# A change to a kernel

A Trainium2 kernel in raw Bass. Each change is traced through the code before it is run; then its result is given, and at the end why.

## The kernel

This version passes the check below. Parts that the changes do not touch are left out, as marked.

~~~python
import struct
from contextlib import ExitStack
import concourse.bass as bass
from concourse import mybir
F32 = mybir.dt.float32
BF16 = mybir.dt.bfloat16
U16 = mybir.dt.uint16
U32 = mybir.dt.uint32
I32 = mybir.dt.int32
ALU = mybir.AluOpType
ACT = mybir.ActivationFunctionType
AX = mybir.AxisListType
P = 128
B, C, H, W = 4, 128, 32, 32
N = H * W
TILES = B * N // P
HEADS, HD = 8, 16
# ... lines 18 to 31 left out
        for sem in self.sems:
# ... lines 33 to 35 left out
class Chain:
    def __init__(self, eng, sem, base=0):
        self.eng, self.sem, self.base, self.n = eng, sem, base, 0
    def __call__(self, ins):
        self.n += 1
        ins.then_inc(self.sem, 1)
        self.eng.wait_ge(self.sem, self.base + self.n)
def hold(eng, sem, value, held):
    eng.wait_ge(sem, value)
    eng.sem_inc(held, 1)
def flat(ap):
    return ap.rearrange("p a b -> p (a b)")
def at(t, i):
    if len(t.shape) == 3:
        return t[:, bass.ds(i, 1), :].rearrange("p o n -> p (o n)")
    return t[:, bass.ds(i, 1), :, :].rearrange("p o a n -> p (o a) n")
class Machine:
    def __init__(self, nc, ctx, ins):
        self.nc, self.ctx, self.ins = nc, ctx, ins
        self.xc = self.sb("x_channels", [P, B, N], F32)
        self.tt = self.xc[:].rearrange("p b (t c) -> p (b t) c", c=C)
        self.xnT = self.sb("normalised_channels", [P, B, N], F32)
        self.ident = self.sb("ident", [P, P], F32)
        self.identb = self.sb("identb", [P, P], BF16)
# ... lines 60 to 65 stand in the diff
    def psum(self, name, shape, ctx):
        return ctx.enter_context(self.nc.psum_tensor(f"{name}_bank", shape, F32))
    def sem(self, name, ctx):
        return ctx.semaphore(name)
def make_identities(m):
    nc = m.nc
    with Stage(nc) as ctx:
        zeroed, made, loaded = (m.sem(f"i_{x}", ctx) for x in ("zeroed", "made", "loaded"))
        block = ctx.enter_context(nc.Block())
        @block.sync
        def _(sp):
            sp.dma_start(m.xc[:], m.ins["x"].rearrange("b c h w -> c b (h w)")).then_inc(loaded, 16)
            sp.wait_ge(loaded, 16)
        @block.gpsimd
        def _(pool):
            pool.memset(m.ident[:], 0.0).then_inc(zeroed, 1)
            pool.memset(m.identb[:], 0.0).then_inc(zeroed, 1)
            pool.wait_ge(zeroed, 2)
            for one in (m.ident, m.identb):
                pool.affine_select(out=one[:], in_=one[:], compare_op=ALU.not_equal, fill=1.0, base=0,
                                   pattern=[[-1, P]], channel_multiplier=1).then_inc(made, 1)
            pool.wait_ge(made, 2)
def group_norm(m, name, out_of, eps=1e-5):
    nc = m.nc
    with Stage(nc) as ctx:
        sb = lambda n, s, dt=F32: m.sb(f"{name}_{n}", s, dt, ctx)
        group, stats, mv, moments = sb("group", [P, P]), sb("stats", [P, B * 2, 6]), sb("mv", [P, B, 2]), sb("moments", [P, 2, B])
        gm, rstd, tmp, epsb = sb("gm", [P, 2, B]), sb("rstd", [P, B]), sb("tmp", [P, B]), sb("eps", [P, 1])
        ps = m.psum(f"{name}_ps", [P, 2 * B], ctx)
        loaded, ready, summed, rooted, dve_step = (m.sem(f"{name}_{x}", ctx) for x in ("loaded", "ready", "summed", "rooted", "dve"))
        block = ctx.enter_context(nc.Block())
        @block.sync
        def _(sp):
            sp.dma_start(group[:], m.ins["c_group"]).then_inc(loaded, 16)
        @block.tensor
        def _(pe):
            pe.wait_ge(loaded, 16)
            pe.wait_ge(ready, 1)
            pe.matmul(ps[:], group[:], flat(moments[:]), start=True, stop=True).then_inc(summed, 1)
        @block.scalar
        def _(act):
            act.wait_ge(ready, 2)
            act.activation(tmp[:], rstd[:], ACT.Sqrt, bias=epsb[:]).then_inc(rooted, 1)
        @block.vector
        def _(dve):
# ... lines 111 to 121 left out
            dve.tensor_tensor(moments[:, 1, :], mv[:, :, 1], tmp[:], ALU.add).then_inc(ready, 1)
# ... lines 123 to 125 left out
            dve.tensor_tensor(rstd[:], gm[:, 1, :], tmp[:], ALU.subtract).then_inc(ready, 1)
            dve.wait_ge(rooted, 1)
            step(dve.reciprocal(rstd[:], tmp[:]))
            for b in range(B):
                src, dst = out_of(b)
                last = dve.tensor_scalar(dst, src, gm[:, 0, b:b + 1], rstd[:, b:b + 1], ALU.subtract, ALU.mult)
            step(last)
def token_norm(m, name, keep=None, collected=None, eps=1e-5):
    nc = m.nc
    G = 4
# ... lines 136 to 170 stand in the diff
                        add_experts(g)
                    tiles = range(g * G, (g + 1) * G)
                    for t in tiles:
                        dve.bn_stats(stats[:, t, :], m.tt[:, t, :]).then_inc(spread, 1)
                    dve.wait_ge(spread, G * (g + 1))
                    for t in tiles:
                        last = dve.bn_aggr(mv[:, t, :], stats[:, t, :])
                    last.then_inc(ready, 1)
                if g >= 1:
                    before = slice((g - 1) * G, g * G)
                    dve.wait_ge(rooted, g)
                    dve.wait_ge(ready, g)
                    step(dve.reciprocal(rstd[:, before], root[:, before]))
                    for t in range(before.start, before.stop):
                        dve.tensor_scalar(xn[:, t, :], m.tt[:, t, :], mv[:, t, 0:1], rstd[:, t:t + 1], ALU.subtract, ALU.mult).then_inc(normed, 1)
        @block.scalar
        def _(act):
            for g in range(GROUPS + 1):
                if g < GROUPS:
                    act.wait_ge(ready, g + 1)
                    act.activation(root[:, g * G:(g + 1) * G], mv[:, g * G:(g + 1) * G, 1], ACT.Sqrt, bias=epsb[:]).then_inc(rooted, 1)
                if g >= 1:
                    act.wait_ge(turned, g)
                    act.activation(m.xnT[:].rearrange("p b n -> p (b n)")[:, (g - 1) * G * P:g * G * P], ps[(g - 1) % 2][:], ACT.Copy).then_inc(taken, 1)
            act.wait_ge(taken, GROUPS)
        @block.tensor
        def _(pe):
            for g in range(GROUPS):
                if g >= 2:
                    pe.wait_ge(taken, g - 1)
                pe.wait_ge(normed, G * (g + 1))
                for t in range(G):
                    last = pe.transpose(ps[g % 2][:, t * P:(t + 1) * P], xn[:, g * G + t, :], m.ident[:])
                last.then_inc(turned, 1)
def one_head_attention(m, name, wq, wk, wv, bq, bk, bv, scale, causal, routed=None):
    nc = m.nc
    T = N // P
    with Stage(nc) as ctx:
        sb = lambda n, s, dt=F32: m.sb(f"{name}_{n}", s, dt, ctx)
        w = sb("w", [P, 3, C])
        bqk, bvb = sb("bqk", [P, 2]), sb("bvb", [P, C])
        xs, q, k, v = sb("xs", [P, N]), sb("q", [P, N]), sb("k", [P, N]), sb("v", [P, T, C])
        neg, rows, inv = sb("neg", [P, T]), sb("rows", [P, T]), sb("inv", [P, T])
# ... lines 214 to 218 left out
        o_ps = m.psum(f"{name}_o", [P, 512], ctx)
        r_ps = m.psum(f"{name}_r", [P, 512], ctx)
# ... lines 221 to 227 stand in the diff
        @block.sync
        def _(sp):
            for i, x in enumerate((wq, wk, wv)):
                sp.dma_start(w[:, i, :], x).then_inc(S["loaded"], 16)
            if not causal:
                sp.dma_start(bqk[:, 0:1], bq.rearrange("(c o) -> c o", o=1)).then_inc(S["loaded"], 16)
                sp.dma_start(bqk[:, 1:2], bk.rearrange("(c o) -> c o", o=1)).then_inc(S["loaded"], 16)
                sp.dma_start(bvb[:], bv.rearrange("(o c) -> o c", o=1).broadcast_to((P, C))).then_inc(S["loaded"], 16)
            else:
                sp.dma_start(tril[:], m.ins["c_tril"]).then_inc(S["loaded"], 16)
            sp.wait_ge(S["loaded"], 16 * (4 if causal else 6))
            if routed:
                clear_routed(sp, None, routed, zeros, zeroed, cleared)
        @block.gpsimd
        def _(pool):
            if routed:
                clear_routed(None, pool, routed, zeros, zeroed, cleared)
            pool.tensor_copy(xs[:], m.xnT[:, 0, :]).then_inc(S["staged"], 1)
            with pool.Fori(0, B - 1) as b:
                hold(pool, S["v_made"], b + 1, S["held"])
                pool.tensor_copy(xs[:], at(m.xnT, b + 1)).then_inc(S["staged"], 1)
# ... lines 249 to 368 left out
                dve.tensor_tensor(tile, r_ps[:, 0:P], tile, ALU.add).then_inc(S["added"], 1)
# ... lines 370 to 425 left out
def turn_activations(m, name, out=None):
    nc = m.nc
    G = 4
    with Stage(nc) as ctx:
        ps = [m.psum(f"{name}_ps{i}", [P, G * P], ctx) for i in range(4)]
        turned, taken, stored = (m.sem(f"{name}_{x}", ctx) for x in ("turned", "taken", "stored"))
        block = ctx.enter_context(nc.Block())
        flat_x = m.xc[:].rearrange("p b n -> p (b n)")
        GROUPS = TILES // G
        @block.tensor
        def _(pe):
            for g in range(GROUPS):
                if g >= 4:
                    pe.wait_ge(taken, g - 3)
                for t in range(G):
                    last = pe.transpose(ps[g % 4][:, t * P:(t + 1) * P], m.tt[:, g * G + t, :], m.ident[:])
                last.then_inc(turned, 1)
        @block.vector
        def _(dve):
            for g in range(GROUPS):
                dve.wait_ge(turned, g + 1)
                dve.tensor_copy(flat_x[:, g * G * P:(g + 1) * G * P], ps[g % 4][:]).then_inc(taken, 1)
        if out is not None:
            @block.sync
            def _(sp):
                for b in range(B):
                    sp.wait_ge(taken, (b + 1) * GROUPS // B)
                    sp.dma_start(out[b].rearrange("c h w -> c (h w)"), m.xc[:, b, :]).then_inc(stored, 16)
                sp.wait_ge(stored, B * 16)
class HeadScratch:
    def __init__(self, nc, name, n):
        self.together = n <= 256
        shape = [3, P, B, n] if self.together else [B, 3, P, n]
        self.q, self.k = (nc.dram_tensor(f"{name}_{x}_parts", shape, BF16, kind="Internal").ap() for x in "qk")
        self.v = nc.dram_tensor(f"{name}_v", [B, min(P, n), n // min(P, n), HEADS * SLOT], F32, kind="Internal").ap()
# ... lines 461 to 467 left out
def many_heads_attention(m, name, n, scratch, out, scale, bias_parts=None, ahead=None):
# ... lines 469 to 473 left out
    whole = scratch.together
# ... lines 475 to 478 left out
    R, SLOTS = UC // T, CPB * T
# ... lines 480 to 485 left out
    with Stage(nc) as ctx:
        sb = lambda nm, s, dt=F32: m.sb(f"{name}_{nm}", s, dt, ctx)
# ... lines 488 to 496 left out
            sums_dram = nc.dram_tensor(f"{name}_sums_d", [4, n], F32, kind="Internal").ap()
            inverse_dram = nc.dram_tensor(f"{name}_inverse_d", [4, n], F32, kind="Internal").ap()
# ... lines 499 to 501 left out
        cleared, biased = m.sem(f"{name}_cleared", ctx), m.sem(f"{name}_biased", ctx)
# ... lines 503 to 506 left out
        scored, exped, mixed, kept, dve_step = (m.sem(f"{name}_{x}", ctx) for x in ("scored", "exped", "mixed", "kept", "dve"))
# ... lines 508 to 510 left out
        zeroed, ahead_loaded = m.sem(f"{name}_zeroed", ctx), m.sem(f"{name}_ahead_loaded", ctx)
        if not whole:
            m.rounds += 2 * B - 1
        block = ctx.enter_context(nc.Block())
# ... lines 515 to 544 left out
        def _(sp):
            def load_qk(b, s, loaded):
                for parts, dram, slots in ((qs, scratch.q, Q_PART), (ks, scratch.k, K_PART)):
                    for slot, level in enumerate(slots):
                        rows = slice(slot * HD, (slot + 1) * HD)
# ... lines 550 to 565 left out
            def rows(b, c):
# ... lines 567 to 705 left out
        def _(act):
            def emit(b, slots):
                for k in range(slots):
                    of, place = behind(b, k, LAG)
                    if of is None:
                        continue
                    group = of * SLOTS + place
                    if not isinstance(group, int) or group >= 2:
                        act.wait_ge(mixed, group - 1)
                    for j in range(4):
                        act.wait_ge(scored, 4 * group + j + 1)
                        to = prob[(4 * (group if whole else place) + j) % 8]
                        act.activation(to[:], t_ps[score_bank(of, place, j)[0]][0:TN, 0:CH], ACT.Exp, scale=scale).then_inc(exped, 1)
            over_batches(act, emit)
# ... lines 720 to 796 left out
        self.loaded = m.sem(f"scale{i}_loaded", ctx)
# ... lines 798 to 805 left out
def conv_head_inputs(m, name, sizes, scratch, padded, taps, ins):
    nc = m.nc
    ROUNDS = [(0, b) for b in range(B)] + [(1, None), (2, None)]
    R = len(ROUNDS)
    FULL = N
    with Stage(nc) as ctx:
        sb = lambda nm, s, dt=F32: m.sb(f"{name}_{nm}", s, dt, ctx)
        weights = [ScaleWeights(m, ctx, i, ins) for i in range(3)]
# ... lines 814 to 825 left out
        block = ctx.enter_context(nc.Block())
# ... lines 827 to 844 left out
        def image(t, r):
            i = ROUNDS[r][0]
            rows = sizes[i] if i == 0 else B * (sizes[i] + 2) - 2
# ... lines 848 to 873 left out
        def _(pool):
            for p in range(2):
                pool.memset(v[:, p, :].rearrange("p (t d) -> p t d", d=SLOT)[:, :, HD:SLOT], 1.0).then_inc(ones, 1)
# ... lines 877 to 952 left out
        def _(dve):
# ... lines 954 to 985 left out
            def pool_by_two(i):
                step = Chain(dve, pool_step, 2 * i)
                size, half, fine, coarse = sizes[i], sizes[i] // 2, padded[i], padded[i + 1]
# ... lines 989 to 1028 left out
        sb = lambda nm, s, dt=F32: m.sb(f"{name}_{nm}", s, dt, ctx)
# ... lines 1030 to 1035 left out
        ones, loaded, staged, qk_made, v_made, qk_kept, taken, cast, left, split, stored = (
            m.sem(f"{name}_{z}", ctx) for z in ("ones", "loaded", "staged", "qk_made", "v_made", "qk_kept", "taken", "cast", "left", "split", "stored"))
        block = ctx.enter_context(nc.Block())
# ... lines 1039 to 1062 left out
        def _(pool):
            for p in range(2):
                pool.memset(v[:, p, :].rearrange("p (t d) -> p t d", d=SLOT)[:, :, HD:SLOT], 1.0).then_inc(ones, 1)
# ... lines 1066 to 1082 left out
        def _(pe):
            pe.wait_ge(loaded, 96)
            with pe.Fori(0, B) as b:
                pe.wait_ge(staged, b + 1)
                pe.wait_ge(qk_kept, 2 * b + 2)
                for i in range(2):
                    for c in range(NC):
                        pe.matmul(qk_ps[i][:, c * CH:(c + 1) * CH], wqk[:, i, :], src[:, c * CH:(c + 1) * CH], start=True, stop=True).then_inc(qk_made, 1)
                pe.wait_ge(taken, b + 1)
                for t in range(T):
                    last = pe.matmul(v_ps[:, t * C:(t + 1) * C], src[:, t * P:(t + 1) * P], wvs[:], start=True, stop=True)
                last.then_inc(v_made, 1)
# ... lines 1095 to 1119 left out
        self.weight = m.sb(f"{name}_weight", [P, TILES, 2], F32, ctx)
        self.slots = [m.sb(f"{name}_slots{i}", [P, TILES], U32, ctx) for i in range(2)]
def route(m, name, n_experts, gate, gate_bias, picks, combine=None, combineT=None):
    nc = m.nc
    E = n_experts
    with Stage(nc) as ctx:
        sb = lambda nm, s, dt=F32: m.sb(f"{name}_{nm}", s, dt, ctx)
        gw, gb, logits, iota = sb("gw", [P, E]), sb("gb", [P, E]), sb("logits", [P, TILES, E]), sb("iota", [P, E])
        top, index, indexf = sb("top", [P, TILES, 8]), sb("index", [P, TILES, 8], U32), sb("indexf", [P, TILES, 2])
        gap, odds, weight = sb("gap", [P, TILES]), sb("odds", [P, TILES]), picks.weight
        ps = m.psum(f"{name}_ps", [P, TILES, E], ctx)
        dT_ps = [m.psum(f"{name}_d{i}", [P, 512], ctx) for i in range(2)] if combineT is not None else None
        loaded, made, counted, compared, exped, combined, turned, taken, dve_step = (
            m.sem(f"{name}_{x}", ctx) for x in ("loaded", "made", "counted", "compared", "exped", "combined", "turned", "taken", "dve"))
        block = ctx.enter_context(nc.Block())
        n_loads = 2 if gate_bias is not None else 1
        @block.sync
        def _(sp):
            sp.dma_start(gw[:], gate).then_inc(loaded, 16)
            if gate_bias is not None:
                sp.dma_start(gb[:], gate_bias.rearrange("(o e) -> o e", o=1).broadcast_to((P, E))).then_inc(loaded, 16)
        @block.gpsimd
        def _(pool):
            pool.iota(iota[:], pattern=[[1, E]], base=0, channel_multiplier=0, allow_small_or_imprecise_dtypes=True).then_inc(counted, 1)
        @block.tensor
        def _(pe):
            pe.wait_ge(loaded, 16 * n_loads)
            for t in range(TILES):
                last = pe.matmul(ps[:, t, :], m.xnT[:].rearrange("p b n -> p (b n)")[:, t * P:(t + 1) * P], gw[:], start=True, stop=True)
            last.then_inc(made, 1)
            if combineT is not None:
                pe.wait_ge(combined, 1)
                for g in range(TILES // 4):
                    if g >= 2:
                        pe.wait_ge(taken, g - 1)
                    for t in range(4):
                        last = pe.transpose(dT_ps[g % 2][0:E, t * P:(t + 1) * P], combine[:, 4 * g + t, :], m.ident[:])
                    last.then_inc(turned, 1)
        @block.scalar
        def _(act):
            act.wait_ge(compared, 1)
            act.activation(odds[:], gap[:], ACT.Exp).then_inc(exped, 1)
        @block.vector
        def _(dve):
# ... lines 1164 to 1181 left out
            dve.wait_ge(counted, 1)
            numbers = iota[:].rearrange("p (o e) -> p o e", o=1).broadcast_to((P, TILES, E))
            for i, to in enumerate(picks.one_hot):
                step(dve.tensor_tensor(to[:], numbers, indexf[:, :, i:i + 1].broadcast_to((P, TILES, E)), ALU.is_equal))
            if combine is not None:
                for i, to in enumerate(picks.one_hot):
                    step(dve.tensor_tensor(to[:], to[:], weight[:, :, i:i + 1].broadcast_to((P, TILES, E)), ALU.mult))
                dve.tensor_tensor(combine[:], picks.one_hot[0][:], picks.one_hot[1][:], ALU.add).then_inc(combined, 1)
            if combineT is not None:
                for g in range(TILES // 4):
                    dve.wait_ge(turned, g + 1)
                    dve.tensor_copy(combineT[:, g, :], dT_ps[g % 2][0:E, :]).then_inc(taken, 1)
# ... lines 1194 to 1212 stand in the diff
    nc = m.nc
    EDGES = targets.shape[0]
    CHUNK, KEYS = 8192, N // P
    CHUNKS = EDGES // CHUNK
    sb = lambda nm, s, dt=F32: m.sb(f"{name}_{nm}", s, dt, ctx)
    raw, a, c_, short = sb("raw", [P, EDGES // P], I32), sb("a", [P, EDGES // P]), sb("c", [P, EDGES // P]), sb("short", [P, EDGES // P], U16)
    text = [sb(f"text{i}", [P, CHUNK + KEYS], U16) for i in range(2)]
    keys, where = sb("keys", [P, KEYS], I32), sb("where", [P, CHUNKS, KEYS], U32)
    place, miss, best, found, index = sb("place", [P, CHUNKS, KEYS]), sb("miss", [P, CHUNKS, KEYS]), sb("best", [P, KEYS]), sb("found", [P, KEYS]), sb("index", [P, KEYS], U32)
    rows, rowsT, wb = sb("rows", [P, KEYS, 4]), sb("rowsT", [4, N]), sb("wb", [4, HEADS])
    bias, rest, parts = sb("bias", [HEADS, N]), sb("rest", [HEADS, N]), sb("parts", [HEADS, 3, N], BF16)
    ps, b_ps = m.psum(f"{name}_ps", [P, N], ctx), m.psum(f"{name}_b", [P, N], ctx)
    dram = nc.dram_tensor(f"{name}_targets", [EDGES], U16, kind="Internal").ap()
    loaded, packed, sent, keyed, keys_set, chunk_in, searched, indexed, ones, masked, turned, kept, summed, split, stored, dve_step = (
        m.sem(f"{name}_{x}", ctx) for x in ("loaded", "packed", "sent", "keyed", "keys_set", "chunk_in", "searched", "indexed",
                                            "ones", "masked", "turned", "kept_", "summed", "split", "stored", "dve"))
    def sync(sp):
# ... lines 1230 to 1235 left out
        for i in range(CHUNKS):
            if i >= 2:
                sp.wait_ge(searched, i - 1)
            sp.dma_start(text[i % 2][:, 0:CHUNK], dram[i * CHUNK:(i + 1) * CHUNK].rearrange("(o e) -> o e", o=1).broadcast_to((P, CHUNK))).then_inc(chunk_in, 16)
# ... lines 1240 to 1246 left out
    def gpsimd(pool):
        pool.wait_ge(indexed, 1)
        for r in range(KEYS):
            pool.indirect_dma_start(out=rows[:, r, 0:3], out_offset=None, in_=attributes,
                                    in_offset=bass.IndirectOffsetOnAxis(ap=index[:, r:r + 1], axis=0)).then_inc(m.gathered, 16)
        pool.wait_ge(m.gathered, 16 * KEYS)
    def vector(dve):
# ... lines 1254 to 1281 left out
        dve.tensor_tensor(rows[:], rows[:], found[:].rearrange("p (k o) -> p k o", o=1).broadcast_to((P, KEYS, 4)), ALU.mult).then_inc(masked, 1)
        dve.wait_ge(turned, 1)
        dve.tensor_copy(rowsT[:], ps[0:4, :]).then_inc(kept, 1)
# ... lines 1285 to 1287 left out
    def tensor(pe):
# ... lines 1289 to 1291 left out
        last.then_inc(turned, 1)
        pe.wait_ge(kept, 1)
# ... lines 1294 to 1297 left out
class ExpertWeights:
# ... lines 1299 to 1302 left out
    def load(self, sp, loaded):
        w1, w2, w3 = self.dram
# ... lines 1305 to 1311 stand in the diff
        beside_sync, beside_prepare, beside_gpsimd, beside_vector, beside_tensor = beside(ctx)
        weights_loaded = m.sem(f"{name}_weights_loaded", ctx)
        sb = lambda nm, s, dt=F32: m.sb(f"{name}_{nm}", s, dt, ctx)
        before, ones = sb("before", [P, P]), sb("ones", [P, P])
        both, total, scan = sb("both", [P, TILES, E]), sb("total", [P, TILES, E]), [sb(f"scan{i}", [P, TILES, E]) for i in range(2)]
        count, tiles_i, tiles, ends = sb("count", [P, E]), sb("tiles_i", [P, E], I32), sb("tiles", [P, E]), [sb(f"ends{i}", [P, E]) for i in range(2)]
# ... lines 1318 to 1324 stand in the diff
            sp.dma_start(before[:], m.ins["c_before"]).then_inc(loaded, 16)
            beside_sync(sp)
            sp.wait_ge(weights_loaded, 48)
# ... lines 1328 to 1333 stand in the diff
            pe.wait_ge(ready, 2)
            pe.matmul(within_ps[:].rearrange("p t e -> p (t e)"), before[:], both[:].rearrange("p t e -> p (t e)"), start=True, stop=True)
            pe.matmul(total_ps[:].rearrange("p t e -> p (t e)"), ones[:], both[:].rearrange("p t e -> p (t e)"), start=True, stop=True).then_inc(counted, 1)
            beside_tensor(pe)
# ... lines 1338 to 1351 stand in the diff
            step = Chain(dve, dve_step)
            dve.tensor_tensor(both[:], picks.one_hot[0][:], picks.one_hot[1][:], ALU.add).then_inc(ready, 1)
            dve.memset(ones[:], 1.0).then_inc(ready, 1)
            dve.wait_ge(counted, 1)
# ... lines 1356 to 1364 left out
            base, slot = scan[now], scan[1 - now]
# ... lines 1366 to 1381 left out
            for i in range(2):
                step(dve.tensor_tensor(both[:], slot[:], picks.one_hot[i][:], ALU.mult))
                step(dve.tensor_reduce(slotf[:, i, :], both[:], AX.X, ALU.add))
                dve.tensor_copy(picks.slots[i][:], slotf[:, i, :]).then_inc(placed, 1)
            dve.wait_ge(numbered, 1)
            step(dve.tensor_tensor(past[:], end[0:1, :].rearrange("p (o e) -> p o e", o=1).broadcast_to((1, ROUTED_TILES, E)),
                                   numbers[:].rearrange("p (t o) -> p t o", o=1).broadcast_to((1, ROUTED_TILES, E)), ALU.is_le))
            step(dve.tensor_reduce(expert[:], past[:], AX.X, ALU.add))
            step(dve.tensor_scalar(expert[:], expert[:], float(E - 1), None, ALU.min))
            step(dve.tensor_copy(routed.tile_expert[:], expert[:]))
            beside_vector(dve)
def routed_experts(m, name, n_experts, weights, routed):
    nc = m.nc
    E, hidden, HC, ST, CHUNK = n_experts, weights.hidden, weights.chunks, STEP_TILES, 5
    w12, w3s = weights.w12, weights.w3
# ... lines 1397 to 1436 stand in the diff
                    pe.wait_ge(made, i * ST + j + 1)
                    pe.matmul(h_ps[j % 2][:], xT[j % 2][:], w12[:, bass.ds(expert, 1), :].rearrange("p o h -> p (o h)"), start=True, stop=True).then_inc(opened, 1)
                    return expert
                def turn_hidden(j):
                    pe.wait_ge(made, i * ST + j + 3)
                    pe.wait_ge(kept, i * ST + j + 1)
                    for k in range(HC):
                        last = pe.transpose(t_ps[j % 2][:, k * P:(k + 1) * P], hid[j % 2][:, k * P:(k + 1) * P], m.ident[:])
                    last.then_inc(turned, 1)
                def closing(j, expert):
                    pe.wait_ge(kept, i * ST + j + 3)
                    pe.wait_ge(y_kept, i * ST + j + 1)
                    for k in range(HC):
                        last = pe.matmul(y_ps[j % 2][:, 0:C], hidT[j % 2][:, k, :], w3s[:, bass.ds(expert, 1), k, :].rearrange("p o c -> p (o c)"), start=(k == 0), stop=(k == HC - 1))
                    last.then_inc(mixed, 1)
                experts = {}
                for slot in range(ST + 3):
                    if slot < ST:
                        turn_x(slot)
                    if 0 <= slot - 1 < ST:
                        experts[slot - 1] = opening(slot - 1)
                    if 0 <= slot - 2 < ST:
                        turn_hidden(slot - 2)
                    if 0 <= slot - 3 < ST:
                        closing(slot - 3, experts.pop(slot - 3))
# ... lines 1462 to 1468 stand in the diff
                    act.activation(xT[j % 2][:], x_ps[j % 2][:, 0:P], ACT.Copy).then_inc(x_kept, 1)
                def open_gate(j):
                    act.wait_ge(opened, i * ST + j + 3)
                    act.wait_ge(made, i * ST + j + 1)
                    act.activation(gate[j % 2][:], h_ps[j % 2][:, 0:hidden], ACT.Silu).then_inc(gated, 1)
                for slot in range(ST + 1):
                    if slot < ST:
# ... lines 1476 to 1478 left out
        @block.vector
        def _(dve):
# ... lines 1481 to 1489 stand in the diff
                    dve.tensor_tensor(hid[j % 2][:], gate[j % 2][:], h_ps[j % 2][:, hidden:2 * hidden], ALU.mult).then_inc(made, 1)
                def keep_hidden(j):
                    dve.wait_ge(turned, i * ST + j + 3)
                    dve.wait_ge(mixed, i * ST + j + 1)
# ... lines 1494 to 1502 stand in the diff
                    if 0 <= slot - 1 < ST:
                        keep_hidden(slot - 1)
                    if 0 <= slot - 2 < ST:
                        keep_y(slot - 2)
def gelu_experts(m, name, n_experts, w1, b1, w2, b2, combine, combineT, xn):
    nc = m.nc
    E, TG = n_experts, 4
    GROUPS = TILES // TG
    with Stage(nc) as ctx:
        sb = lambda nm, s, dt=F32: m.sb(f"{name}_{nm}", s, dt, ctx)
# ... lines 1513 to 1517 left out
        loaded, staged, opened, made, mixed, biased, bias_added, added = (
            m.sem(f"{name}_{x}", ctx) for x in ("loaded", "staged", "opened", "made", "mixed", "biased", "bias_added", "added"))
        block = ctx.enter_context(nc.Block())
        @block.sync
        def _(sp):
            sp.dma_start(w1s[:], w1.rearrange("e c h -> c e h")).then_inc(loaded, 16)
            sp.dma_start(w2s[:], w2.rearrange("e h c -> h e c")).then_inc(loaded, 16)
            sp.dma_start(b1s[:], b1).then_inc(loaded, 16)
            sp.dma_start(b2s[:], b2).then_inc(loaded, 16)
# ... lines 1527 to 1550 left out
        def _(act):
            act.wait_ge(loaded, 64)
            with act.Fori(0, GROUPS) as g:
                for e in range(E):
                    act.wait_ge(opened, g * E + e + 1)
                    if e >= 2:
                        act.wait_ge(mixed, g * E + e - 1)
                    act.activation(hid[e % 2][:], h_ps[e % 2][:], ACT.Gelu, bias=b1s[:, e:e + 1]).then_inc(made, 1)
        @block.vector
        def _(dve):
# ... lines 1561 to 1564 left out
            def add_group(g, further):
                group = m.tt[:, bass.ds(g * TG, TG), :]
# ... lines 1567 to 1573 left out
                for e in range(E):
                    dve.wait_ge(mixed, g * E + e + 1)
                    dve.wait_ge(added, 2 + g * E + e)
                    for t in range(TG):
                        tile = m.tt[:, bass.ds(g * TG + t, 1), :].rearrange("p o c -> p (o c)")
                        weight = combine[:, bass.ds(g * TG + t, 1), e:e + 1].rearrange("p o e -> p (o e)")
# ... lines 1580 to 1590 left out
        for to, _ in self.padded:
            pool.memset(to[:], 0.0).then_inc(zeroed, 1)
    def load(self, sp, zeroed, loaded):
        for to, dram in self.plain:
            sp.dma_start(to, dram).then_inc(loaded, 16)
        sp.wait_ge(zeroed, len(self.padded))
        for to, rows in self.padded:
# ... lines 1598 to 1602 left out
def output_projection(m, name, heads_out, wp, bob):
    nc = m.nc
    T = N // P
    with Stage(nc) as ctx:
        sb = lambda nm, s, dt=F32: m.sb(f"{name}_{nm}", s, dt, ctx)
        src, total = [sb(f"src{i}", [P, 2, N]) for i in range(2)], [sb(f"total{i}", [P, T, C]) for i in range(2)]
        ps = [m.psum(f"{name}_ps{i}", [P, T, C], ctx) for i in range(2)]
        staged, made, taken, added = (m.sem(f"{name}_{x}", ctx) for x in ("staged", "made", "taken", "added"))
        block = ctx.enter_context(nc.Block())
        @block.scalar
        def _(act):
            act.sem_inc(made, 2)
            with act.Fori(0, B // 2) as i:
                for p in range(2):
                    b = 2 * i + p
                    act.wait_ge(made, b + 1)
                    act.activation(src[p][:], heads_out[:, :, bass.ds(b, 1), :].rearrange("p h o n -> p (h o) n"), ACT.Copy).then_inc(staged, 1)
        @block.tensor
        def _(pe):
            with pe.Fori(0, B // 2) as i:
                for p in range(2):
                    b = 2 * i + p
                    pe.wait_ge(staged, b + 1)
                    pe.wait_ge(taken, b + 1)
                    for t in range(T):
                        for half in range(2):
                            last = pe.matmul(ps[p][:, t, :], src[p][:, half, t * P:(t + 1) * P], wp[:, half, :], start=(half == 0), stop=(half == 1))
                    last.then_inc(made, 1)
        @block.vector
        def _(dve):
            dve.sem_inc(taken, 2)
            dve.sem_inc(added, 2)
            with dve.Fori(0, B // 2) as i:
                for p in range(2):
                    b = 2 * i + p
                    dve.wait_ge(made, b + 3)
                    dve.wait_ge(added, b + 1)
                    dve.tensor_tensor(total[p][:], ps[p][:], bob[:].rearrange("p (o c) -> p o c", o=1).broadcast_to((P, T, C)), ALU.add).then_inc(taken, 1)
                    dve.wait_ge(taken, b + 3)
                    tokens = at(m.xc, b)
                    dve.tensor_tensor(tokens, tokens, total[p][:].rearrange("p t c -> p (t c)"), ALU.add).then_inc(added, 1)
def fuse_scales(m, name, outs, wp, up2, up4, fb):
    nc = m.nc
    with Stage(nc) as ctx:
        sb = lambda nm, s, dt=F32: m.sb(f"{name}_{nm}", s, dt, ctx)
        s2, s4, f = sb("s2", [P, 2, 256]), sb("s4", [P, 2, 64]), sb("f", [P, 3, C])
        f_ps, ps = m.psum(f"{name}_f", [P, 4, C], ctx), m.psum(f"{name}_ps", [P, N], ctx)
        staged, projected, kept, fused, added = (m.sem(f"{name}_{x}", ctx) for x in ("staged", "projected", "kept_", "fused", "added"))
        block = ctx.enter_context(nc.Block())
# ... lines 1652 to 1703 left out
                def _(sp):
                    for i in range(3):
                        for j, kind in enumerate(("dw", "pos")):
                            sp.dma_start(taps[i][:, j, 0:9], ins[f"L1_conv_{kind}_w"][i].rearrange("c o y x -> c (o y x)")).then_inc(tap_loaded, 16)
                            sp.dma_start(taps[i][:, j, 9:10], ins[f"L1_conv_{kind}_b"][i].rearrange("(c o) -> c o", o=1)).then_inc(tap_loaded, 16)
                    sp.wait_ge(tap_loaded, 12 * 16)
                @block.gpsimd
                def _(pool):
                    for one in padded:
                        pool.memset(one[:], 0.0).then_inc(bordered, 1)
                    pool.wait_ge(bordered, 3)
# ... lines 1715 to 1728 left out
def hybrid_kernel(nc, ins, out):
    with ExitStack() as ctx:
# ... lines 1731 to 1736 left out
        token_norm(m, "ln2")
        with ExitStack() as layer:
            routed = Routed(m, layer)
            one_head_attention(m, "attn2", ins["L2_attn_WQ"], ins["L2_attn_WK"], ins["L2_attn_WV"], None, None, None, C ** -0.5, True, routed)
            picks = Picks(m, layer, "pick", 16)
            weights = ExpertWeights(m, layer, 16, 2 * C, ins["L2_ffn_w1"], ins["L2_ffn_w2"], ins["L2_ffn_w3"])
# ... lines 1743 to 1754 stand in the diff
            head_inputs(m, "in3", scratch, *(ins[f"L3_attn_{x}"] for x in ("Wq", "Wk", "Wv", "bq", "bk", "bv")), k_scale=HD ** -0.5)
            wo, bo = m.sb("wo", [P, 2, C], F32, layer), m.sb("bo", [P, C], F32, layer)
            ahead = Ahead([(bo[:], ins["L3_attn_bo"].rearrange("(o c) -> o c", o=1).broadcast_to((P, C)))], [(wo, ins["L3_attn_Wo"])])
            many_heads_attention(m, "heads3", N, scratch, heads_out, 1.0, bias_parts, ahead)
            output_projection(m, "project", heads_out, wo, bo)
# ... lines 1760 to 1766 stand in the diff
def spreading_matrix(factor):
    import numpy as np
    def line(fine):
        at_ = (np.arange(fine) + 0.5) / factor - 0.5
        weight = np.maximum(0.0, 1.0 - np.abs(at_[None, :] - np.arange(fine // factor)[:, None]))
        return weight / weight.sum(0, keepdims=True)
    return np.kron(line(H), line(W)).astype(np.float32)
def kernel(**inputs):
# ... lines 1775 to 1789 left out
    for name in arrays:
        arrays[name] = np.ascontiguousarray(arrays[name])
        ins[name] = nc.dram_tensor(name, arrays[name].shape, mybir.dt.from_np(arrays[name].dtype), kind="ExternalInput").ap()
# ... lines 1793 to 1795 left out
~~~

## The check

Each version is built for the chip and then run in the instruction-level simulator with its race detector on. The run must end, and the outputs must be finite and agree with the reference within bounds. A version can fail by a data race, a semaphore race, a deadlock, NaN or inf, wrong values, a read of memory that it has not written, or a refusal by the build. The simulator fills memory that was never written with NaN and refuses most reads of bytes that still belong to an earlier tile. The race detector takes semaphore waits and drains, with what follows from them, as order. Queue order serves between TensorE's matmuls and transposes, except in the row-tile case below; on another engine it does not order a compute instruction's write after an earlier compute instruction's read, whatever the distance. It also counts as data races, when nothing orders them, two engines on one PSUM bank and 32-partition quadrant, reads included; two matmuls from different row tiles of one tiling mode into one bank and quadrant; and two Pool instructions in which different Q7 cores both read or both write the same 16 partitions, the cores being counted from each operand's start partition. A wait on an engine's compute instruction covers its earlier compute instructions. Most reads of SBUF or PSUM bytes last written under another tensor's name are refused, padding included.

## Change 1, to the kernel above

~~~diff
--- before.py
+++ after.py
@@ -60,6 +60,7 @@
         self.sums_out, self.sums_in, self.inverse_out, self.inverse_in, self.gathered = (
             nc.alloc_semaphore(x) for x in ("sums_out", "sums_in", "inverse_out", "inverse_in", "gathered"))
         self.rounds = 0
+        self.y_out = [nc.alloc_semaphore(f"y_out{i}") for i in range(STEP_TILES // 5)]
         self.scattered, self.fetched = nc.alloc_semaphore("scattered"), [nc.alloc_semaphore(f"fetched{i}") for i in range(8)]
     def sb(self, name, shape, dt, ctx=None):
         return (ctx or self.ctx).enter_context(self.nc.sbuf_tensor(name, shape, dt))
@@ -136,35 +137,32 @@
     GROUPS = TILES // G
     with Stage(nc) as ctx:
         sb = lambda n, s, dt=F32: m.sb(f"{name}_{n}", s, dt, ctx)
-        xn = keep if keep is not None else sb("xn", [P, TILES, C])
+        xn = keep if keep is not None else sb("xn", [P, TILES, C])[:]
         stats, mv = sb("stats", [P, TILES, 6]), sb("mv", [P, TILES, 2])
         root, rstd, epsb = sb("root", [P, TILES]), sb("rstd", [P, TILES]), sb("eps", [P, 1])
-        got = sb("got", [P, TILES, 2, C]) if collected is not None else None
+        got = [sb(f"got{i}", [P, TILES, C]) for i in range(2)] if collected is not None else None
         ps = [m.psum(f"{name}_ps{i}", [P, G * P], ctx) for i in range(2)]
         added, spread, ready, rooted, normed, turned, taken, dve_step = (
             m.sem(f"{name}_{x}", ctx) for x in ("added", "spread", "ready", "rooted", "normed", "turned", "taken", "dve"))
         block = ctx.enter_context(nc.Block())
-        @block.gpsimd
-        def _(pool):
+        @block.sync
+        def _(sp):
             if collected is not None:
-                picks, routed = collected
-                for t in range(TILES):
-                    for i, slots in enumerate(picks.slots):
-                        pool.indirect_dma_start(out=got[:, t, i, :], out_offset=None, in_=routed.y,
-                                                in_offset=bass.IndirectOffsetOnAxis(ap=slots[:, t:t + 1], axis=0)).then_inc(m.fetched[t // G], 16)
+                for g in range(GROUPS):
+                    for i in range(2):
+                        rows = collected.y[i * TILES * P:(i + 1) * TILES * P, :].rearrange("(p t) c -> p t c", t=TILES)
+                        sp.dma_start(got[i][:, g * G:(g + 1) * G, :], rows[:, g * G:(g + 1) * G, :]).then_inc(m.fetched[g], 16)
         @block.vector
         def _(dve):
             step = Chain(dve, dve_step)
             step(dve.memset(epsb[:], eps))
             def add_experts(g):
-                dve.wait_ge(m.fetched[g], 2 * G * 16)
-                for i in range(2):
-                    if i == 1:
-                        dve.wait_ge(added, (2 * g + 1) * G)
-                    for t in range(g * G, (g + 1) * G):
-                        dve.scalar_tensor_tensor(out=m.tt[:, t, :], in0=got[:, t, i, :], scalar=collected[0].weight[:, t, i:i + 1], in1=m.tt[:, t, :],
-                                                 op0=ALU.mult, op1=ALU.add).then_inc(added, 1)
-                dve.wait_ge(added, (2 * g + 2) * G)
+                dve.wait_ge(m.fetched[g], 2 * 16)
+                group = slice(g * G, (g + 1) * G)
+                dve.tensor_tensor(got[0][:, group, :], got[0][:, group, :], got[1][:, group, :], ALU.add).then_inc(added, 1)
+                dve.wait_ge(added, 2 * g + 1)
+                dve.tensor_tensor(m.tt[:, group, :], m.tt[:, group, :], got[0][:, group, :], ALU.add).then_inc(added, 1)
+                dve.wait_ge(added, 2 * g + 2)
             for g in range(GROUPS + 1):
                 if g < GROUPS:
                     if collected is not None:
@@ -221,7 +219,7 @@
         names = ("loaded", "staged", "qk_made", "v_made", "qk_kept", "v_kept", "scored", "maxed", "exped", "masked", "turned", "turn_kept",
                  "mixed", "inverted", "scaled", "out_turned", "added", "dve", "held")
         S = {x: m.sem(f"{name}_{x}", ctx) for x in names}
-        zeros = sb("zeros", [P, STEP_TILES * C]) if routed else None
+        zeros = sb("zeros", [P, STEP_TILES, ROW]) if routed else None
         zeroed, cleared = m.sem(f"{name}_zeroed", ctx), m.sem(f"{name}_cleared", ctx)
         block = ctx.enter_context(nc.Block())
         width = lambda t: (t + 1) * P if causal else N
@@ -1194,19 +1192,27 @@
                 dve.wait_ge(taken, TILES // 4)
 ROUTED_TILES = 2 * TILES + 16
 STEP_TILES = 40
+ROW = C + 2
+SPARE = 2 * TILES * P
 class Routed:
     def __init__(self, m, ctx):
         rows = (ROUTED_TILES + STEP_TILES) * P
-        self.x = m.nc.dram_tensor("routed_x", [rows, C], F32, kind="Internal").ap()
-        self.y = m.nc.dram_tensor("routed_y", [ROUTED_TILES * P, C], F32, kind="Internal").ap()
+        self.x = m.nc.dram_tensor("routed_x", [rows, ROW], F32, kind="Internal").ap()
+        self.y = m.nc.dram_tensor("expert_y", [SPARE + ROUTED_TILES * P, C], F32, kind="Internal").ap()
         self.tile_expert = m.sb("tile_expert", [1, ROUTED_TILES], I32, ctx)
 def clear_routed(sp, pool, routed, zeros, zeroed, cleared):
+    rows = routed.x.rearrange("(k r p) c -> k p r c", p=P, r=STEP_TILES)
     if pool is not None:
         pool.memset(zeros[:], 0.0).then_inc(zeroed, 1)
+        pool.wait_ge(zeroed, 1)
+        for k in range(rows.shape[0]):
+            if k >= 1:
+                pool.wait_ge(cleared, 16 * k)
+            pool.iota(zeros[:, :, C:C + 1], pattern=[[P, STEP_TILES]], base=SPARE + k * STEP_TILES * P, channel_multiplier=1,
+                      allow_small_or_imprecise_dtypes=True).then_inc(zeroed, 1)
     if sp is not None:
-        sp.wait_ge(zeroed, 1)
-        rows = routed.x.rearrange("(k p r) c -> k p (r c)", p=P, r=STEP_TILES)
         for k in range(rows.shape[0]):
+            sp.wait_ge(zeroed, 2 + k)
             sp.dma_start(rows[k], zeros[:]).then_inc(cleared, 16)
         sp.wait_ge(cleared, 16 * rows.shape[0])
 def edge_bias(m, name, ctx, targets, attributes, we, be, bias_parts):
@@ -1305,7 +1311,7 @@
         sp.dma_start(self.w12[:, :, 0:self.hidden], w1.rearrange("e c h -> c e h")).then_inc(loaded, 16)
         sp.dma_start(self.w12[:, :, self.hidden:], w2.rearrange("e c h -> c e h")).then_inc(loaded, 16)
         sp.dma_start(self.w3[:], w3.rearrange("e (k h) c -> h e k c", k=self.chunks)).then_inc(loaded, 16)
-def dispatch_tokens(m, name, picks, routed, xn, weights, beside):
+def dispatch_tokens(m, name, picks, routed, rows, weights, beside):
     nc = m.nc
     E = picks.one_hot[0].shape[2]
     with Stage(nc) as ctx:
@@ -1318,7 +1324,8 @@
         slotf = sb("slotf", [P, 2, TILES])
         numbers, past, expert = sb("numbers", [1, ROUTED_TILES]), sb("past", [1, ROUTED_TILES, E]), sb("expert", [1, ROUTED_TILES])
         within_ps, total_ps = m.psum(f"{name}_within", [P, TILES, E], ctx), m.psum(f"{name}_total", [P, TILES, E], ctx)
-        loaded, ready, counted, numbered, placed, dve_step = (m.sem(f"{name}_{x}", ctx) for x in ("loaded", "ready", "counted", "numbered", "placed", "dve"))
+        loaded, ready, counted, numbered, placed, doubled, aimed, dve_step = (
+            m.sem(f"{name}_{x}", ctx) for x in ("loaded", "ready", "counted", "numbered", "placed", "doubled", "aimed", "dve"))
         block = ctx.enter_context(nc.Block())
         @block.sync
         def _(sp):
@@ -1328,6 +1335,11 @@
         @block.scalar
         def _(act):
             weights.load(act, weights_loaded)
+            for h in range(2):
+                half = slice(h * TILES // 2, (h + 1) * TILES // 2)
+                act.activation(rows[:, half, 1, 0:C], rows[:, half, 0, 0:C], ACT.Copy).then_inc(doubled, 1)
+            for i in range(2):
+                act.activation(rows[:, :, i, C + 1], picks.weight[:, :, i], ACT.Copy).then_inc(doubled, 1)
         @block.tensor
         def _(pe):
             pe.wait_ge(loaded, 16)
@@ -1338,14 +1350,18 @@
         @block.gpsimd
         def _(pool):
             pool.iota(numbers[:], pattern=[[1, ROUTED_TILES]], base=0, channel_multiplier=0, allow_small_or_imprecise_dtypes=True).then_inc(numbered, 1)
+            for i in range(2):
+                pool.iota(rows[:, :, i, C:C + 1], pattern=[[1, TILES]], base=i * TILES * P, channel_multiplier=TILES, allow_small_or_imprecise_dtypes=True).then_inc(aimed, 1)
             beside_prepare(pool)
+            pool.wait_ge(aimed, 2)
+            pool.wait_ge(doubled, 4)
             pool.wait_ge(placed, 2)
             for t in range(TILES):
                 if t == 3 * TILES // 4:
                     beside_gpsimd(pool)
-                for slots in picks.slots:
+                for i, slots in enumerate(picks.slots):
                     pool.indirect_dma_start(out=routed.x, out_offset=bass.IndirectOffsetOnAxis(ap=slots[:, t:t + 1], axis=0),
-                                            in_=xn[:, t, :], in_offset=None).then_inc(m.scattered, 16)
+                                            in_=rows[:, t, i, :], in_offset=None).then_inc(m.scattered, 16)
             pool.wait_ge(m.scattered, 16 * 2 * TILES)
         @block.vector
         def _(dve):
@@ -1397,40 +1413,45 @@
     CHUNKS, STEPS = ST // CHUNK, ROUTED_TILES // ST
     with Stage(nc) as ctx:
         sb = lambda nm, s, dt=F32: m.sb(f"{name}_{nm}", s, dt, ctx)
-        xs, ys = sb("xs", [P, ST, C]), sb("ys", [P, ST, C])
+        xs, ys, aims = sb("xs", [P, ST, ROW]), sb("ys", [P, ST, C]), sb("aims", [P, ST], U32)
         pairs = lambda nm, s: [sb(f"{nm}{i}", s) for i in range(2)]
         xT, gate, hid, hidT = pairs("xT", [P, P]), pairs("gate", [P, hidden]), pairs("hid", [P, hidden]), pairs("hidT", [P, HC, P])
         x_ps, h_ps, t_ps, y_ps = ([m.psum(f"{name}_{x}{i}", [P, 512], ctx) for i in range(2)] for x in ("xp", "hp", "tp", "yp"))
-        x_in, y_out = [m.sem(f"{name}_x_in{q}", ctx) for q in range(CHUNKS)], [m.sem(f"{name}_y_out{q}", ctx) for q in range(CHUNKS)]
-        x_turned, x_kept, opened, gated, made, turned, kept, mixed, y_kept = (
-            m.sem(f"{name}_{x}", ctx) for x in ("x_turned", "x_kept", "opened", "gated", "made", "turned", "kept_", "mixed", "y_kept"))
+        x_in, y_out = [m.sem(f"{name}_x_in{q}", ctx) for q in range(CHUNKS)], m.y_out
+        x_turned, x_kept, opened, gated, made, turned, kept, mixed, y_kept, aimed = (
+            m.sem(f"{name}_{x}", ctx) for x in ("x_turned", "x_kept", "opened", "gated", "made", "turned", "kept_", "mixed", "y_kept", "aimed"))
         block = ctx.enter_context(nc.Block())
         x_tiles = routed.x.rearrange("(t p) c -> p t c", p=P)
-        y_tiles = routed.y.rearrange("(t p) c -> p t c", p=P)
         @block.sync
         def _(sp):
             for q in range(CHUNKS):
                 sp.dma_start(xs[:, q * CHUNK:(q + 1) * CHUNK, :], x_tiles[:, q * CHUNK:(q + 1) * CHUNK, :]).then_inc(x_in[q], 16)
-            with sp.Fori(0, STEPS) as i:
+            for i in range(STEPS):
                 for q in range(CHUNKS):
-                    sp.wait_ge(x_turned, i * ST + (q + 1) * CHUNK)
+                    sp.wait_ge(y_kept, 2 + i * ST + (q + 1) * CHUNK)
                     sp.dma_start(xs[:, q * CHUNK:(q + 1) * CHUNK, :], x_tiles[:, bass.ds((i + 1) * ST + q * CHUNK, CHUNK), :]).then_inc(x_in[q], 16)
-                    sp.wait_ge(y_kept, 2 + i * ST + (q + 1) * CHUNK)
-                    sp.dma_start(y_tiles[:, bass.ds(i * ST + q * CHUNK, CHUNK), :], ys[:, q * CHUNK:(q + 1) * CHUNK, :]).then_inc(y_out[q], 16)
             for q in range(CHUNKS):
-                sp.wait_ge(y_out[q], 16 * (STEPS + 1))
                 sp.wait_ge(x_in[q], 16 * (STEPS + 1))
+        @block.gpsimd
+        def _(pool):
+            for i in range(STEPS):
+                for j in range(ST):
+                    pool.wait_ge(y_kept, 3 + i * ST + j)
+                    pool.indirect_dma_start(out=routed.y, out_offset=bass.IndirectOffsetOnAxis(ap=aims[:, j:j + 1], axis=0),
+                                            in_=ys[:, j, :], in_offset=None).then_inc(y_out[j // CHUNK], 16)
+            for q in range(CHUNKS):
+                pool.wait_ge(y_out[q], 16 * CHUNK * STEPS)
         @block.tensor
         def _(pe):
             pe.sem_inc(opened, 2)
             pe.sem_inc(turned, 2)
             pe.sem_inc(mixed, 2)
-            with pe.Fori(0, STEPS) as i:
+            for i in range(STEPS):
                 def turn_x(j):
                     if j % CHUNK == 0:
                         pe.wait_ge(x_in[j // CHUNK], 16 * i + 16)
                     pe.wait_ge(x_kept, i * ST + j + 1)
-                    pe.transpose(x_ps[j % 2][:, 0:P], xs[:, j, :], m.ident[:]).then_inc(x_turned, 1)
+                    pe.transpose(x_ps[j % 2][:, 0:P], xs[:, j, 0:C], m.ident[:]).then_inc(x_turned, 1)
                 def opening(j):
                     expert = pe.value_load(routed.tile_expert[0:1, bass.ds(i * ST + j, 1)], min_val=0, max_val=E - 1)
                     pe.wait_ge(x_kept, i * ST + j + 3)
@@ -1462,7 +1483,7 @@
         @block.scalar
         def _(act):
             act.sem_inc(x_kept, 2)
-            with act.Fori(0, STEPS) as i:
+            for i in range(STEPS):
                 def keep_x(j):
                     act.wait_ge(x_turned, i * ST + j + 1)
                     act.wait_ge(opened, i * ST + j + 1)
@@ -1481,9 +1502,7 @@
             dve.sem_inc(made, 2)
             dve.sem_inc(kept, 2)
             dve.sem_inc(y_kept, 2)
-            for q in range(CHUNKS):
-                dve.sem_inc(y_out[q], 16)
-            with dve.Fori(0, STEPS) as i:
+            for i in range(STEPS):
                 def make(j):
                     dve.wait_ge(gated, i * ST + j + 1)
                     dve.wait_ge(turned, i * ST + j + 1)
@@ -1494,9 +1513,14 @@
                     dve.tensor_copy(hidT[j % 2][:].rearrange("p k t -> p (k t)"), t_ps[j % 2][:, 0:HC * P]).then_inc(kept, 1)
                 def keep_y(j):
                     if j % CHUNK == 0:
-                        dve.wait_ge(y_out[j // CHUNK], 16 * i + 16)
+                        q = j // CHUNK
+                        dve.wait_ge(x_in[q], 16 * i + 16)
+                        if i >= 1:
+                            dve.wait_ge(y_out[q], 16 * CHUNK * i)
+                        dve.tensor_copy(aims[:, j:j + CHUNK], xs[:, j:j + CHUNK, C]).then_inc(aimed, 1)
+                        dve.wait_ge(aimed, CHUNKS * i + q + 1)
                     dve.wait_ge(mixed, i * ST + j + 3)
-                    dve.tensor_copy(ys[:, j, :], y_ps[j % 2][:, 0:C]).then_inc(y_kept, 1)
+                    dve.tensor_scalar(ys[:, j, :], y_ps[j % 2][:, 0:C], xs[:, j, C + 1:C + 2], None, ALU.mult).then_inc(y_kept, 1)
                 for slot in range(ST + 2):
                     if slot < ST:
                         make(slot)
@@ -1743,12 +1767,12 @@
             bias_parts = nc.dram_tensor("bias_parts", [3, HEADS, N], BF16, kind="Internal").ap()
             beside = lambda ctx: edge_bias(m, "edges", ctx, ins["targets"], ins["attributes"], ins["L3_attn_We"], ins["L3_attn_be"], bias_parts)
             with ExitStack() as inputs:
-                xn = m.sb("xn3", [P, TILES, C], F32, inputs)
-                token_norm(m, "ln3", keep=xn)
+                rows = m.sb("rows3", [P, TILES, 2, ROW], F32, inputs)
+                token_norm(m, "ln3", keep=rows[:, :, 0, 0:C])
                 route(m, "route2", 16, ins["L2_ffn_gate_w"], ins["L2_ffn_gate_b"], picks)
-                dispatch_tokens(m, "dispatch", picks, routed, xn, weights, beside)
+                dispatch_tokens(m, "dispatch", picks, routed, rows, weights, beside)
             routed_experts(m, "experts2", 16, weights, routed)
-            token_norm(m, "ln4", collected=(picks, routed))
+            token_norm(m, "ln4", collected=routed)
         with ExitStack() as layer:
             heads_out = m.sb("heads_out", [P, 2, B, N], F32, layer)
             scratch = HeadScratch(nc, "edge", N)
@@ -1760,7 +1784,7 @@
         with ExitStack() as layer:
             combine, combineT = m.sb("combine3", [P, TILES, 8], F32, layer), m.sb("combineT3", [8, TILES // 4, 512], F32, layer)
             xn = m.sb("xn5", [P, TILES, C], F32, layer)
-            token_norm(m, "ln5", keep=xn)
+            token_norm(m, "ln5", keep=xn[:])
             route(m, "route3", 8, ins["L3_ffn_router_w"], None, Picks(m, layer, "pick3", 8), combine, combineT)
             gelu_experts(m, "experts3", 8, ins["L3_ffn_w1"], ins["L3_ffn_b1"], ins["L3_ffn_w2"], ins["L3_ffn_b2"], combine, combineT, xn)
         turn_activations(m, "to_channels", out)
~~~

### Trace

1. Hunks in order.
 - `Machine` gains `m.y_out`, 40 // 5 = 8 semaphores outside any stage.
 - `token_norm`: `xn` becomes an access pattern, `got` becomes two [P,32,128] buffers, gathers on Pool become plain SP loads on `m.fetched[g]`, and `add_experts` becomes two adds.
 - `one_head_attention`/`clear_routed`: `zeros` is [P,40,130]; Pool writes an index column per block, under `zeroed` and `cleared`.
 - `Routed`: `x` has 130-wide rows, `y` has 8192 + 10240 rows.
 - `dispatch_tokens`: ScalarE fills copies and weights (`doubled`), Pool fills indices (`aimed`), and scatters use 130-wide rows.
 - `routed_experts`: loops are unrolled, `aims` is new, the linear SP store becomes scatters on Pool, SP refills on `y_kept`, and the weight multiplies in `keep_y`.
 - `hybrid_kernel`: `rows3` [P,32,2,130], and `keep` passed as a pattern.

2. Constants: TILES = 4·1024/128 = 32, ROUTED_TILES = 80, STEPS = 2, CHUNKS = 8, SPARE = 8192. `routed_x` has 120·128 = 15360 rows, so `rows.shape[0]` is 3.

3. `clear_routed`. The memset brings `zeroed` to 1 and Pool waits for it. At k=0 the iota writes column C with 8192 + p + 128r, `zeroed` = 2; SP's `wait_ge(zeroed, 2 + k)` passes and the DMA starts. At k=1 Pool waits `cleared` 16 before overwriting, base 13312, `zeroed` = 3; at k=2 it waits 32, base 18432, `zeroed` = 4. SP ends on 48. Can the two lock? SP's first wait is on `loaded`, which its own DMAs meet, and Pool waits only for DMAs that SP has already been released to issue. Every DMA read of `zeros` is ended by `cleared` before the next iota. Column C+1 remains zero from the memset. The layout "(k r p)" puts tile r, partition p at row k·5120 + 128r + p, which agrees with the iota.

4. Are padding destinations in bounds? Steps 0 and 1 read tiles 0..79, whose indices reach 8192 + 10239 = 18431; `expert_y` has 18432 rows. Block k=2 holds 18432..23551, out of bounds if used. It enters `xs` only through the last refill (`(i + 1) * ST` = 80 for i=1), and no `keep_y` follows that. So those numbers never become `aims`.

5. `rows3` contents. `token_norm` writes `[:, :, 0, 0:C]`. ScalarE copies halves 0:16 and 16:32 into copy 1, then two weight columns: `doubled` = 4. Pool's two iotas give i·4096 + 32p + t in column C: `aimed` = 2. All 130 columns of both copies are written under this name before the scatters, which wait `aimed` 2, `doubled` 4 and `placed` 2. ScalarE's and Pool's writes run at once, but to different columns, so to no common byte. `picks.weight` comes from the earlier `route` stage. Lines 1356-1364 and 1366-1381 of the vector block are left out, so a write of `picks.weight` there cannot be excluded, though nothing printed needs one.

6. Are operands legal there? Both iotas and the ScalarE copies stay in SBUF. The iota output is [P,32,1] against a one-dimensional pattern of 32; element counts agree. Whether the builder insists on equal rank is not shown; the Trainium skill does not say. Indices stay below 2^24, so float32 holds them exactly.

7. Scatter width: destination row 130 and source `rows[:, t, i, :]` 130 agree. The slots address rows of `routed.x`. Clears ended in an earlier stage.

8. `routed_experts`, first trip. SP loads 8 chunks, `x_in[q]` = 16. `turn_x(0)` waits 16. `keep_y(0)` waits `x_in[0]` 16, casts `xs[:, 0:5, C]` into `aims`, `aimed` = 1, waits 1, waits `mixed` 3, then multiplies `y_ps[0]` by `xs[:, 0, C+1:C+2]` and brings `y_kept` to 3. Only one tensor comes from PSUM, and the pointer scalar is [P,1] float32. Pool's first wait is `3 + 0 + 0` = 3, so `ys` tile 0 and `aims` are done; a wait on the multiply covers the earlier cast.

9. Refill. SP waits `2 + 0 + 5` = 7 for chunk 0: five `keep_y` done, so every vector read of columns C and C+1 there is over. Are the TensorE transposes over too? `keep_y(4)` waited `mixed` 7, produced by a later TensorE instruction, which covers the transpose. The old `x_turned` wait would not cover the vector reads; the new one does. After refill `x_in[0]` = 32; step 1 waits for 32. The last SP wait is 48: one initial load plus two refills.

10. Second trip. At i=1, j=0 VectorE waits `y_out[0]` ≥ 80 = 16·5·1. Five DMAs share that semaphore, and the Trainium skill's DMA page warns that shared counts can mix transfers. Can a step-1 scatter fill the count? It needs `y_kept` 43, produced after this wait. The full 80 therefore means all five of step 0, so `ys` and `aims` chunk 0 are free. At q=7 `aimed` is waited at 16 and `y_out[7]` at 80. Pool ends on 160 for each q. The removed `sem_inc(y_out[q], 16)` went with the removed zero-trip wait.

11. Deadlock? Pool's step-0 chunk-0 scatters need `y_kept` 3..7, SP's refill 7. TensorE waits at step 1, tile 0 for `x_in[0]` 32. VectorE must finish tiles 38 and 39 of step 0 without step 1: TensorE's inner loop runs ST + 3 slots, so `closing(39)` precedes `turn_x(0)` of step 1. VectorE's ST + 2 slots finish `keep_y(39)` before step 1. No ring remains.

12. Unrolling. The closures are called inside their own trip, so `i` is right, and `bass.ds` gets integers. TensorE now makes 80 `value_load` calls where the loop body made 40. Register reuse is the builder's business and is not settled by any printed line; it is a residual risk.

13. `expert_y` rows 0..8191: each (i, p, t) occurs once, so each row has one writer and each scatter's 128 indices are unique, padding included, as the DMA page of the Trainium skill requires of duplicates. Pool waits for all `y_out` before its block ends; the next stage reads.

14. `token_norm` ln4. Slice i·4096.. viewed "(p t)" gives row 32p + t, matching step 5. Two SP loads per group give `fetched[g]` 32, which is the full sum and waited. The adds: `added` = 2g+1 then 2g+2, each waited, so group 7 ends on 16. Weight was applied in step 8, so the sum equals the old weighted sum. `collected=routed` matches `collected.y`.

15. Space: `rows3` takes 33280 bytes where `xn3` took 16384. Visible dispatch buffers: expert weights 49152 (inferred sizes), `xc`+`xnT` 32768, `text` 32800, edge rows and bias about 18500, scans and `past` about 15500, picks about 4600. With `rows3` this is about 187 KB before the edge-count buffers, whose size is not shown, against about 208 KiB (212992 bytes). It fits unless edges are very many. `rows3` is freed before `xs` and `ys`.

16. Weighing: no ordering, bounds or value fault follows. The riskiest access is the Pool scatter reading `ys` and `aims`, closed by `dve.wait_ge(y_out[q], 16 * CHUNK * i)` on reuse and by the `y_kept` wait on first use. What remains is builder-side: registers, iota rank and space. The forecast is a pass.

Verdict before the run: it passes the check (chance of passing: 77 in 100).

### Result

The version passed the check.

## Why change 1 passed

A near version failed with a data race:

~~~text
RaceCondition: Single-core race (core 0)
WRITE(expert_y) without proper synchronization with prior op WRITE(expert_y) that updates y_out0 to 48, but this WRITE only waited on y_out0 >= 0. Both are SDMA packets (numbered per (queue, engine) ring, over the whole run, in the order their producers registered them): prior is packet #102 on SWDGE queue 0 (qPoolDynamic) engine 0; current is packet #107 on SWDGE queue 0 (qPoolDynamic) engine 0: same ring (engine 0), but no packet from #102 up to (not including) #107 carries DMB or WB, and a bit on the later packet itself orders nothing before it. Remedy: DMB or WB on the earlier packet (or o [cut]
[cut]
~~~

From that version to this one:

~~~diff
--- before.py
+++ after.py
@@ -1199,15 +1199,19 @@
         rows = (ROUTED_TILES + STEP_TILES) * P
         self.x = m.nc.dram_tensor("routed_x", [rows, ROW], F32, kind="Internal").ap()
-        self.y = m.nc.dram_tensor("expert_y", [SPARE + P, C], F32, kind="Internal").ap()
+        self.y = m.nc.dram_tensor("expert_y", [SPARE + ROUTED_TILES * P, C], F32, kind="Internal").ap()
         self.tile_expert = m.sb("tile_expert", [1, ROUTED_TILES], I32, ctx)
 def clear_routed(sp, pool, routed, zeros, zeroed, cleared):
+    rows = routed.x.rearrange("(k r p) c -> k p r c", p=P, r=STEP_TILES)
     if pool is not None:
         pool.memset(zeros[:], 0.0).then_inc(zeroed, 1)
         pool.wait_ge(zeroed, 1)
-        pool.iota(zeros[:, :, C:C + 1], pattern=[[0, STEP_TILES]], base=SPARE, channel_multiplier=1, allow_small_or_imprecise_dtypes=True).then_inc(zeroed, 1)
+        for k in range(rows.shape[0]):
+            if k >= 1:
+                pool.wait_ge(cleared, 16 * k)
+            pool.iota(zeros[:, :, C:C + 1], pattern=[[P, STEP_TILES]], base=SPARE + k * STEP_TILES * P, channel_multiplier=1,
+                      allow_small_or_imprecise_dtypes=True).then_inc(zeroed, 1)
     if sp is not None:
-        sp.wait_ge(zeroed, 2)
-        rows = routed.x.rearrange("(k r p) c -> k p r c", p=P, r=STEP_TILES)
         for k in range(rows.shape[0]):
+            sp.wait_ge(zeroed, 2 + k)
             sp.dma_start(rows[k], zeros[:]).then_inc(cleared, 16)
         sp.wait_ge(cleared, 16 * rows.shape[0])
~~~

The scatters in `routed_experts` are issued by Pool one per tile, and each waits directly only on `y_kept`; in step 0 nothing waits on `y_out` before a scatter, and in step 1 VectorE's `y_out` waits order a scatter only after step 0's scatters of its own and earlier chunks. Many are therefore in flight together. The Trainium skill's DMA page states that two DMAs through the same engine are not ordered and that the same queue is not a substitute for a wait on the completion semaphore, so these scatters, all of them writes of `expert_y`, are safe only if no two that can be in flight together name the same row of it.

Real tokens have distinct rows below 8192. Padding rows were the weak place. The near version filled column C with `pattern=[[0, STEP_TILES]], base=SPARE`, so padding in partition p of every tile aimed at row 8192 + p, and `expert_y` held only `SPARE + P` rows. Its message shows two unordered writes of `expert_y`, the earlier bringing `y_out0` to 48 (the third scatter on that semaphore), the later having "only waited on y_out0 >= 0". The message does not name the tiles; since the lines that differ change only where padding goes, and real rows are distinct, the two writes met on a spare row, which means padding of one partition.

Here `pattern=[[P, STEP_TILES]], base=SPARE + k * STEP_TILES * P, channel_multiplier=1` gives each row of `routed_x` its own index, 8192 plus its number, and `expert_y` holds 18432 rows, enough for the 80 tiles that are scattered. Pool rewrites the column only after `pool.wait_ge(cleared, 16 * k)`. In the near version spare rows are never read back, as `ln4` loads rows 0 to 8191; its effect on a chip is not run.

The trace in hindsight. Step 3 decided it: the index is base plus 128r plus p, equal to 8192 plus the row number. Step 4 rightly bounds those used at 18431. Step 13 says each of rows 0..8191 has one writer and that each scatter's indices are unique, but it stops short of saying that padding rows of different scatters must differ. Step 16 names the reuse of `ys` and `aims` as riskiest; the near version broke at the destination instead. The result settles the doubts on iota rank (step 6), `value_load` registers (step 12) and space (step 15, which rested on buffers of unseen size). The left-out vector lines of step 5 did not make a fault either.

To carry over. When a linear store becomes several in-flight scatters, check that padding indices too differ between scatters, not only within one, unless a completion wait separates them.
